# A change to a kernel

A Trainium2 kernel in Tile for eight cores. Each change is traced through the code before it is run; then its result is given, and at the end why.

## The inputs

From the reference program:

~~~python
kernel_name = 'mk_adaln_d1_jaxref_r8_272dc4'
~~~

The reference program's inputs, by name, type and shape, before any split over the cores:

~~~text
L0_attn_x: bfloat16 [8, 256, 256]
L0_attn_rms1_w: bfloat16 [256]
L0_attn_rms2_w: bfloat16 [256]
L0_attn_Wq: bfloat16 [256, 1536]
L0_attn_Wk: bfloat16 [256, 1536]
L0_attn_Wv: bfloat16 [256, 3072]
L0_attn_Wa: bfloat16 [256, 32]
L0_attn_Wb: bfloat16 [256, 32]
L0_attn_Wg: bfloat16 [256, 3072]
L0_attn_dt_bias: bfloat16 [32]
L0_attn_A_log: bfloat16 [32]
L0_attn_conv_q_w: bfloat16 [1536, 4]
L0_attn_conv_k_w: bfloat16 [1536, 4]
L0_attn_conv_v_w: bfloat16 [3072, 4]
L0_attn_gnorm_w: bfloat16 [96]
L0_attn_Wo: bfloat16 [3072, 256]
L0_attn_W1: bfloat16 [256, 704]
L0_attn_W3: bfloat16 [256, 704]
L0_attn_W2: bfloat16 [704, 256]
L0_ffn_gate_w: bfloat16 [256, 8]
L0_ffn_w1: bfloat16 [8, 256, 128]
L0_ffn_b1: bfloat16 [8, 128]
L0_ffn_w2: bfloat16 [8, 128, 256]
L0_ffn_b2: bfloat16 [8, 256]
L0_ffn_shared_w1: bfloat16 [256, 256]
L0_ffn_shared_b1: bfloat16 [256]
L0_ffn_shared_w2: bfloat16 [256, 256]
L0_ffn_shared_b2: bfloat16 [256]
L0_c: bfloat16 [8, 256]
L0_wmod: bfloat16 [256, 1536]
~~~

## The kernel

This version passes the check below.

~~~python
from contextlib import ExitStack
from concourse import bass, mybir
F32 = mybir.dt.float32
BF = mybir.dt.bfloat16
I32 = mybir.dt.int32
AF = mybir.ActivationFunctionType
ALU = mybir.AluOpType
AX = mybir.AxisListType
CORES = ("core_a", "core_b", "hbm")
T, D = 256, 256
H, DK, DV = 32, 48, 96
NG, GH = 8, 4
INTER = 704
RMS_EPS = 1e-5
L2_EPS = 1e-6
LN_EPS = 1e-5
def input_shard_spec():
    return {
        "L0_attn_x": (CORES, None, None),
        "L0_c": (CORES, None),
    }
def kernel(tc, ins, outs):
    nc = tc.nc
    out = outs[0][:, :, :]
    ins = {k: v[tuple(slice(None) for _ in v.shape)] for k, v in ins.items()}
    es = ExitStack()
    with es:
        const = es.enter_context(tc.tile_pool(name="const", bufs=1))
        work = es.enter_context(tc.tile_pool(name="work", bufs=2))
        grp = es.enter_context(tc.tile_pool(name="grp", bufs=1))
        rot = es.enter_context(tc.tile_pool(name="rot", bufs=3))
        psum = es.enter_context(tc.tile_pool(name="psum", bufs=2, space=bass.MemoryType.PSUM))
        _body(tc, nc, ins, out, const, work, grp, rot, psum)
def _body(tc, nc, ins, out, const, work, grp, rot, psum):
    NOSYNC = mybir.DependencyInfo(mybir.DependencyClass.NoSync, mybir.DependencyReason.DATA)
    V, S, G, PE = nc.vector, nc.scalar, nc.gpsimd, nc.tensor
    class Bank:
        def __init__(self, shape, dtype=F32, tag="d", bufs=4):
            self.t = psum.tile(shape, dtype, name="ps_" + tag, tag=tag, bufs=bufs)
            self.last = None
        def mm(self, o, lhsT, rhs, start=True, stop=True):
            i = PE.matmul(o, lhsT=lhsT, rhs=rhs, start=start, stop=stop, skip_group_check=True)
            self._chain(i)
        def tr(self, o, in_, ident):
            self._chain(PE.transpose(o, in_, ident))
        def _chain(self, i):
            self.first = getattr(self, "first", None) or i
            if self.last is not None:
                tc.add_manual_dep(i.ins, self.last, NOSYNC, reason="bank order")
            self.last = i.ins.name
    def rsqrt(x, n, tag, e=None):
        e = e or V
        y = work.tile([128, n], F32, name=tag + "y", tag=f"rsy{n}{tag}")
        t = work.tile([128, n], F32, name=tag + "t", tag=f"rst{n}{tag}")
        e.tensor_scalar(y[:].bitcast(I32), x.bitcast(I32), -0.5, 1597463007.0, ALU.mult, ALU.add)
        for it in range(2):
            if e is V:
                e.tensor_tensor(t[:], x, y[:], ALU.mult)
                e.scalar_tensor_tensor(t[:], t[:], -0.5, y[:], ALU.mult, ALU.mult)
                e.scalar_tensor_tensor(x if it == 1 else y[:], t[:], 1.5, y[:], ALU.add, ALU.mult)
            else:
                e.tensor_tensor(t[:], x, y[:], ALU.mult)
                e.tensor_tensor(t[:], t[:], y[:], ALU.mult)
                e.tensor_scalar(t[:], t[:], -0.5, 1.5, ALU.mult, ALU.add)
                e.tensor_tensor(x if it == 1 else y[:], t[:], y[:], ALU.mult)
    def after(i, names):
        for x in names:
            tc.add_manual_dep(i.ins, x, NOSYNC, reason="order")
    def bc(ap, shape):
        return ap.to_broadcast(shape)
    xt = const.tile([128, 2, 256], BF, name="xt")
    xt_d = ins["L0_attn_x"][0].rearrange("(a p) d -> p a d", p=128)
    wmod = grp.tile([128, 2, 1536], BF, name="wmod", tag="wmod", bufs=1)
    wmod_d = ins["L0_wmod"].rearrange("(k p) n -> p k n", p=128)
    ct = const.tile([128, 2], BF, name="ct")
    nc.scalar.dma_start(out=ct[:], in_=ins["L0_c"][0].rearrange("(k p) -> p k", p=128))
    nc.sync.dma_start(out=xt[:], in_=xt_d)
    nc.sync.dma_start(out=wmod[:, :, 0:512], in_=wmod_d[:, :, 0:512])
    rms1 = const.tile([128, 2], BF, name="rms1")
    nc.sync.dma_start(out=rms1[:], in_=ins["L0_attn_rms1_w"].rearrange("(k p) -> p k", p=128))
    wab = const.tile([128, 2, 64], BF, name="wab")
    nc.sync.dma_start(out=wab[:, :, 0:32], in_=ins["L0_attn_Wa"].rearrange("(k p) n -> p k n", p=128))
    nc.sync.dma_start(out=wab[:, :, 32:64], in_=ins["L0_attn_Wb"].rearrange("(k p) n -> p k n", p=128))
    cwqk_in = const.tile([16, 2, 2, 192], BF, name="cwqk_in")
    nc.sync.dma_start(out=cwqk_in[:, 0], in_=ins["L0_attn_conv_k_w"].rearrange("(h r c) k -> h r (c k)", r=2, c=DK))
    nc.sync.dma_start(out=cwqk_in[:, 1], in_=ins["L0_attn_conv_q_w"].rearrange("(h r c) k -> h r (c k)", r=2, c=DK))
    alog = const.tile([128, 32], BF, name="alog")
    nc.sync.dma_start(out=alog[:], in_=bc(ins["L0_attn_A_log"].unsqueeze(0), [128, 32]))
    dtb = const.tile([128, 32], BF, name="dtb")
    nc.sync.dma_start(out=dtb[:], in_=bc(ins["L0_attn_dt_bias"].unsqueeze(0), [128, 32]))
    cwv_in = const.tile([24, 512], BF, name="cwv_in")
    nc.sync.dma_start(out=cwv_in[:], in_=ins["L0_attn_conv_v_w"].rearrange("(i p) k -> i (p k)", p=128))
    wk_d = ins["L0_attn_Wk"].rearrange("(k p) n -> p k n", p=128)
    wq_d = ins["L0_attn_Wq"].rearrange("(k p) n -> p k n", p=128)
    wv_d = ins["L0_attn_Wv"].rearrange("(k p) n -> p k n", p=128)
    wg_d = ins["L0_attn_Wg"].rearrange("(k p) n -> p k n", p=128)
    wqks = [const.tile([128, 2, 2, 2, 2, 64], BF, name=f"wqk{i}") for i in range(3)]
    def group_weights(g):
        wqk = wqks[g % 3]
        wv = grp.tile([128, 2, 384], BF, name="wv", bufs=3)
        wg = grp.tile([128, 2, 384], BF, name="wg", bufs=3)
        for w, src in enumerate((wk_d, wq_d)):
            for k in range(2):
                nc.sync.dma_start(out=wqk[:, k, w, :, :, 0:48], in_=src[:, k, g * 192:(g + 1) * 192].rearrange("p (h r c) -> p h r c", r=2, c=DK))
        nc.sync.dma_start(out=wv[:], in_=wv_d[:, :, g * 384:(g + 1) * 384])
        nc.sync.dma_start(out=wg[:], in_=wg_d[:, :, g * 384:(g + 1) * 384])
        return wqk, wv, wg
    ones = const.tile([128, 128], BF, name="ones")
    V.memset(ones[:], 1.0)
    ident = const.tile([128, 128], BF, name="ident")
    G.affine_select(out=ident[:], in_=ones[:], pattern=[[1, 128]], compare_op=ALU.is_equal, fill=0.0, base=0, channel_multiplier=-1)
    for x in wqks:
        V.memset(x[:, :, :, :, :, 48:64], 0.0)
    base = grp.tile([79, 5, 128], BF, name="base", tag="X", bufs=2)
    V.memset(base[0:64, 4], -30000.0)
    V.memset(base[64:79, 4], 1.0)
    V.memset(base[0:64, 0:4], 1.0)
    V.memset(base[64:79, 0:4], 0.0)
    G.affine_select(out=base[0:64, 4], in_=base[0:64, 4], pattern=[[1, 128]], compare_op=ALU.is_ge, fill=0.0, base=-2, channel_multiplier=-2)
    G.affine_select(out=base[0:64, 0:4], in_=base[0:64, 0:4], pattern=[[0, 4], [-1, 128]], compare_op=ALU.is_ge, fill=0.0, base=1, channel_multiplier=2)
    for a in range(3):
        G.affine_select(out=base[64:76, 0:4], in_=base[64:76, 0:4], pattern=[[-1, 4], [0, 128]], compare_op=ALU.not_equal, fill=1.0, base=-4 * a, channel_multiplier=1)
    dL = grp.tile([79, 8, 2, 128], BF, name="dL", tag="BP", bufs=3)
    dR = const.tile([79, 4, 8, 2, 128], BF, name="dR", tag="dR")
    def stats2(src, tagp):
        st = work.tile([128, 2, 6], F32, name=tagp + "st", tag="lnst")
        mv = work.tile([128, 2, 2], F32, name=tagp + "mv", tag="lnmv")
        for c in range(2):
            V.bn_stats(out=st[:, c], in_=src[:, c])
            V.bn_aggr(out=mv[:, c], in_=st[:, c])
        return mv
    def ln_scale(src, tagp):
        mv = stats2(src, tagp)
        rs = work.tile([128, 2], F32, name=tagp + "rs", tag="lnrs")
        V.tensor_scalar(rs[:], mv[:, :, 1], LN_EPS, None, ALU.add)
        rsqrt(rs[:], 2, "")
        return mv, rs
    def rms_scaled(dst, src, tagp):
        mv = stats2(src, tagp)
        ms = work.tile([128, 2], F32, name=tagp + "ms", tag="lnrs")
        V.tensor_tensor(ms[:], mv[:, :, 0], mv[:, :, 0], ALU.mult)
        V.scalar_tensor_tensor(ms[:], ms[:], RMS_EPS, mv[:, :, 1], ALU.add, ALU.add)
        rsqrt(ms[:], 2, "")
        for c in range(2):
            V.tensor_scalar(dst[:, c], src[:, c], ms[:, c:c + 1], None, ALU.mult)
    def transposed(dst, src, wcol, bcol=None):
        for k in range(2):
            b = Bank([128, 256], BF)
            for c in range(2):
                b.tr(b.t[:, c * 128:(c + 1) * 128], src[:, c, k * 128:(k + 1) * 128], ident[:])
            if bcol is None:
                i = V.tensor_scalar(dst[:, k], b.t[:], wcol[:, k:k + 1], None, ALU.mult)
            else:
                i = V.tensor_scalar(dst[:, k], b.t[:], wcol[:, k:k + 1], bcol[:, k:k + 1], ALU.mult, ALU.add)
        return [i.ins.name]
    ln_mv, ln_rs = ln_scale(xt, "ln1")
    cth = work.tile([128, 2], F32, name="cth")
    S.activation(cth[:], ct[:], AF.Tanh, scale=0.5)
    V.tensor_scalar(cth[:], cth[:], 0.5, 0.5, ALU.mult, ALU.add)
    cs = work.tile([128, 2], F32, name="cs")
    V.tensor_tensor(cs[:], cth[:], ct[:], ALU.mult)
    csb = const.tile([128, 2, 128], BF, name="csb")
    V.tensor_copy(out=csb[:], in_=bc(cs[:].unsqueeze(2), [128, 2, 128]))
    mod = const.tile([128, 6, 256], F32, name="mod")
    ea = work.tile([128, 32], F32, name="ea")
    ea_i = S.activation(ea[:], alog[:], AF.Exp)
    def mod_part(i):
        b = Bank([128, 512])
        for k in range(2):
            b.mm(b.t[:], csb[:, k], wmod[:, k, i * 512:(i + 1) * 512], start=k == 0, stop=k == 1)
        V.tensor_copy(out=mod[:, 2 * i:2 * i + 2], in_=b.t[:].rearrange("p (a d) -> p a d", a=2))
    def one_plus(i):
        V.tensor_scalar(mod[:, i], mod[:, i], 1.0, None, ALU.add)
    def clamp(i):
        both = work.tile([128, 2, 256], F32, name="clamp", tag="h2", bufs=1)
        a, s = both[:, 0], both[:, 1]
        V.scalar_tensor_tensor(a, mod[:, i], -1.0, mod[:, i], ALU.mult, ALU.max)
        V.tensor_scalar(a, a, 0.25, None, ALU.max)
        V.tensor_scalar(s, mod[:, i], 0.0, 2.0, ALU.is_ge, ALU.mult)
        V.tensor_scalar(s, s, -1.0, None, ALU.add)
        V.tensor_tensor(mod[:, i], a, s, ALU.mult)
    mod_part(0)
    one_plus(1)
    for i in range(3):
        S.copy(out=dR[:, i].rearrange("p g c t -> p (g c) t"), in_=bc(base[:, i].unsqueeze(1), [79, 16, 128]))
    spl = work.tile([128, 2], F32, name="spl")
    after(S.activation(spl[:], cth[:], AF.Softplus), [ea_i.ins.name])
    gw = {0: group_weights(0)}
    cps = Bank([128, 2, 4, 16], BF)
    cwqk = const.tile([128, 16, 2, 4], BF, name="cwqk")
    V.memset(cwqk[:], 0.0)
    for w in range(2):
        for r in range(2):
            v = cwqk_in[:, w, r].rearrange("h (c k) -> h c k", k=4)
            for k in range(4):
                cps.tr(cps.t[r * 64:r * 64 + 48, w, k], v[:, :, k], ident[0:16, 0:16])
    for r in range(2):
        V.tensor_copy(out=cwqk[r * 64:r * 64 + 48], in_=cps.t[r * 64:r * 64 + 48].rearrange("p w k h -> p h w k"))
    cps = Bank([128, 4, 24], BF)
    cwv = const.tile([128, 24, 4], BF, name="cwv")
    v = cwv_in[:].rearrange("i (c k) -> i c k", k=4)
    for k in range(4):
        cps.tr(cps.t[:, k], v[:, :, k], ident[0:24, 0:24])
    V.tensor_copy(out=cwv[:], in_=cps.t[:].rearrange("p k i -> p i k"))
    h = const.tile([128, 2, 256], F32, name="h", tag="h")
    hr = work.tile([128, 2, 256], BF, name="hr", tag="ff", bufs=1)
    for c in range(2):
        V.tensor_scalar(h[:, c], xt[:, c], ln_mv[:, c, 0:1], ln_rs[:, c:c + 1], ALU.subtract, ALU.mult)
        V.tensor_tensor(h[:, c], h[:, c], mod[:, 1], ALU.mult)
        V.tensor_tensor(h[:, c], h[:, c], mod[:, 0], ALU.add)
    rms_scaled(hr, h, "r1")
    hT = const.tile([128, 2, 256], BF, name="hT")
    rms1f = const.tile([128, 2], F32, name="rms1f")
    V.tensor_copy(out=rms1f[:], in_=rms1[:])
    transposed(hT, hr, rms1f)
    onef = work.tile([128, 128], F32, name="onef", bufs=1)
    V.memset(onef[:], 1.0)
    triu = const.tile([128, 128], F32, name="triu")
    G.affine_select(out=triu[:], in_=onef[:], pattern=[[1, 128]], compare_op=ALU.is_ge, fill=0.0, base=0, channel_multiplier=-1)
    sfx = const.tile([128, 128], F32, name="sfx")
    G.affine_select(out=sfx[:], in_=onef[:], pattern=[[-1, 128]], compare_op=ALU.is_ge, fill=0.0, base=-1, channel_multiplier=1)
    blk1 = const.tile([128, 2], BF, name="blk1")
    V.memset(blk1[:], 0.0)
    V.memset(blk1[0:64, 0:1], 1.0)
    V.memset(blk1[64:128, 1:2], 1.0)
    hsel = const.tile([128, 2, 4, 128], BF, name="hsel")
    V.memset(hsel[:], 1.0)
    hv = hsel[:].rearrange("p a s (r c) -> p a s r c", r=2)
    for a in range(2):
        G.affine_select(out=hv[:, a], in_=hv[:, a], pattern=[[-4, 4], [-1, 2], [0, 64]], compare_op=ALU.is_equal, fill=0.0, base=-2 * a, channel_multiplier=1)
    st2s = [const.tile([128, 128], BF, name=f"st2_{i}") for i in range(2)]
    for x in st2s:
        V.memset(x[:], 0.0)
    wmask = const.tile([128, 5, 64], BF, name="wmask")
    V.memset(wmask[:], -1.0)
    for n in range(5):
        wm = wmask[:, n].rearrange("p (a b) -> p a b", b=1 << n)
        G.affine_select(out=wm, in_=wm, pattern=[[-(2 << n), 64 >> n], [0, 1 << n]], compare_op=ALU.is_ge, fill=0.0, base=-(1 << n), channel_multiplier=1)
        G.affine_select(out=wm, in_=wm, pattern=[[2 << n, 64 >> n], [0, 1 << n]], compare_op=ALU.is_ge, fill=0.0, base=(2 << n) - 1, channel_multiplier=-1)
        G.affine_select(out=wm, in_=wm, pattern=[[-(2 << n), 64 >> n], [-1, 1 << n]], compare_op=ALU.not_equal, fill=1.0, base=0, channel_multiplier=1)
    NPB = 4
    pbuf = [const.tile([128, 2, 259], BF, name=f"pbuf{i}") for i in range(NPB)]
    for p in pbuf:
        V.memset(p[:, :, 0:3], 0.0)
    bab = Bank([128, 2, 64])
    for c in range(2):
        for k in range(2):
            bab.mm(bab.t[:, c], hT[:, k, c * 128:(c + 1) * 128], wab[:, k], start=k == 0, stop=k == 1)
    sp = work.tile([128, 2, 32], F32, name="sp")
    sp_in = V.tensor_tensor(sp[:], bab.t[:, :, 0:32], bc(dtb[:].unsqueeze(1), [128, 2, 32]), ALU.add)
    sp_i = S.activation(sp[:], sp[:], AF.Softplus)
    beta = const.tile([128, 2, 32], F32, name="beta")
    btmp = work.tile([128, 2, 32], F32, name="btmp", bufs=1)
    V.tensor_copy(out=btmp[:], in_=bab.t[:, :, 32:64])
    V.tensor_tensor(sp[:], sp[:], bc(ea[:].unsqueeze(1), [128, 2, 32]), ALU.mult)
    after(V.tensor_copy(out=dL[:].rearrange("p g c t -> p (g c) t"), in_=bc(base[:, 4].unsqueeze(1), [79, 16, 128])), [sp_in.ins.name])
    after(V.tensor_copy(out=dR[:, 3].rearrange("p g c t -> p (g c) t"), in_=bc(base[:, 3].unsqueeze(1), [79, 16, 128])), [sp_in.ins.name])
    g3 = work.tile([128, 2, 3, 4, 8], F32, name="g3", bufs=1)
    for c in range(2):
        V.tensor_scalar(g3[:, c], bc(sp[:, c].rearrange("p (g i) -> p i g", i=4).unsqueeze(1), [128, 3, 4, 8]), -1.0, -88.0, ALU.mult, ALU.max)
    bG = Bank([96, 2, 128])
    for c in range(2):
        bG.mm(bG.t[:, c], g3[:, c].rearrange("p a i g -> p (a i g)"), triu[:])
    bcum = Bank([128, 2, 32])
    for c, m in ((0, sfx), (1, triu)):
        bcum.mm(bcum.t[:, c], m[:], g3[:, c, 0].rearrange("p i g -> p (i g)"))
    par = work.tile([96, 2, 128], BF, name="gpart", bufs=1)
    r1 = work.tile([96, 2, 128], F32, name="gr1", bufs=1)
    mid = work.tile([96, 2, 128], BF, name="gmid", bufs=1)
    V.tensor_copy(out=par[:], in_=bG.t[:])
    V.tensor_tensor(r1[:], bG.t[:], par[:], ALU.subtract)
    V.tensor_copy(out=mid[:], in_=r1[:])
    V.tensor_tensor(r1[64:96], r1[64:96], mid[64:96], ALU.subtract)
    V.tensor_copy(out=par[32:64], in_=mid[32:64])
    V.tensor_copy(out=par[64:96], in_=r1[64:96])
    npar = work.tile([96, 2, 128], BF, name="npar", bufs=1)
    npar_i = V.tensor_scalar(npar[:], par[:], -1.0, None, ALU.mult)
    for i in range(3):
        rows = slice(32 * i, 32 * i + 32)
        nc.sync.dma_start(out=dR[76 + i:77 + i].rearrange("p i g c t -> p (i g) (c t)"), in_=par[rows].rearrange("p c t -> p (c t)"))
        nc.scalar.dma_start(out=dL[64 + 4 * i:68 + 4 * i].rearrange("p g c t -> p g (c t)"), in_=npar[rows].rearrange("p c t -> p (c t)"))
    Wbuf = [[const.tile([128, 8, 128], BF, name=f"Wn{i}_{n}") for n in range(7)] for i in range(2)]
    for i in range(2):
        for n in range(7):
            after(V.tensor_copy(out=Wbuf[i][n][:], in_=bc(ident[:].unsqueeze(1), [128, 8, 128])), [npar_i.ins.name])
    ecum = const.tile([128, 2, 32], F32, name="ecum")
    cume = work.tile([128, 2, 32], F32, name="cume", bufs=1)
    V.tensor_copy(out=cume[:].rearrange("p c (g i) -> p c i g", i=4), in_=bcum.t[:].rearrange("p c (i g) -> p c i g", i=4))
    E = const.tile([128, 32, 2, 128], BF, name="E", tag="E")
    last_exp = None
    early_silu = []
    e_first = []
    def decay_group(g):
        nonlocal last_exp
        for c in range(2):
            h0 = g * GH
            b = Bank([128, 4, 128])
            b.mm(b.t[:], dL[:, g, c], dR[:, :, g, c])
            if g == 0:
                e_first.append(b.last)
            last_exp = S.activation(E[:, h0:h0 + 4, c], b.t[:], AF.Exp)
            if g == 0 and c == 0:
                after(last_exp, early_silu)
            G.affine_select(out=E[:, h0:h0 + 4, c], in_=E[:, h0:h0 + 4, c], pattern=[[0, 4], [1, 128]],
                            compare_op=ALU.is_ge, fill=0.0, base=0, channel_multiplier=-1)
    S.activation(beta[:], btmp[:], AF.Tanh, scale=0.5)
    V.tensor_scalar(beta[:], beta[:], 0.5, 0.5, ALU.mult, ALU.add)
    gw[1] = group_weights(1)
    gw[2] = group_weights(2)
    nc.sync.dma_start(out=wmod[:, :, 512:1536], in_=wmod_d[:, :, 512:1536])
    wo = const.tile([128, 24, 256], BF, name="wo")
    wo_d = ins["L0_attn_Wo"].rearrange("(i p) n -> p i n", p=128)
    for i in range(2):
        nc.sync.dma_start(out=wo[:, i * 12:(i + 1) * 12], in_=wo_d[:, i * 12:(i + 1) * 12])
    gnw = const.tile([128, 3], BF, name="gnw")
    gn_d = ins["L0_attn_gnorm_w"].unsqueeze(1)
    for i, p0, p1, c0 in ((0, 0, 96, 0), (0, 96, 128, 0), (1, 0, 64, 32), (1, 64, 128, 0), (2, 0, 32, 64), (2, 32, 128, 0)):
        nc.sync.dma_start(out=gnw[p0:p1, i:i + 1], in_=gn_d[c0:c0 + p1 - p0])
    rms2 = const.tile([128, 2], BF, name="rms2")
    nc.sync.dma_start(out=rms2[:], in_=ins["L0_attn_rms2_w"].rearrange("(k p) -> p k", p=128))
    rms2f = const.tile([128, 2], F32, name="rms2f")
    V.tensor_copy(out=rms2f[:], in_=rms2[:])
    def fold_gnorm():
        gnf = const.tile([128, 3], F32, name="gnf")
        V.tensor_copy(out=gnf[:], in_=gnw[:])
        wov = wo[:].rearrange("p (a i) n -> p a i n", i=3)
        for i in range(3):
            V.tensor_scalar(wov[:, :, i], wov[:, :, i], gnf[:, i:i + 1], None, ALU.mult)
    pcnt = [0]
    def next_p():
        pcnt[0] += 1
        return pbuf[pcnt[0] % NPB]
    oacc = const.tile([128, 2, 256], F32, name="oacc")
    st = [dict() for _ in range(NG)]
    def silu(out, in_):
        i = S.activation(out, in_, AF.Silu)
        if last_exp is None:
            after(i, [sp_i.ins.name])
            early_silu.append(i.ins.name)
        else:
            after(i, [last_exp.ins.name])
    def conv(g):
        me = st[g]
        wqk, wv, wg = gw.pop(g)
        kq = me["kq"] = grp.tile([128, 2, 8, 128], BF, name="kq", tag="kq", bufs=4)
        bss = Bank([128, 2, 4, 2], tag="s", bufs=1)
        hs = slice(g * GH, (g + 1) * GH)
        ps, pv = [None] * 2, []
        def diag(out, w, n):
            G.affine_select(out=out, in_=bc(w.unsqueeze(2), [128, n, 128]), pattern=[[0, n], [1, 128]],
                            compare_op=ALU.is_equal, fill=0.0, base=0, channel_multiplier=-1)
        def qk_project(hl):
            b = Bank([128, 2, 256], tag="pc", bufs=3)
            for w in range(2):
                for k in range(2):
                    b.mm(b.t[:, w], wqk[:, k, w, hl].rearrange("p r c -> p (r c)"), hT[:, k], start=k == 0, stop=k == 1)
            if g == 1:
                after(b.first, e_first)
            p = ps[hl] = next_p()
            S.copy(out=p[:, :, 3:259], in_=b.t[:])
        def qk_conv(hl):
            hp = g * 2 + hl
            dg = rot.tile([128, 8, 128], BF, name="dgqk", tag="dgqk", bufs=2)
            diag(dg[:], cwqk[:, hp].rearrange("p w k -> p (w k)"), 8)
            p = ps[hl]
            cb = Bank([128, 2, 256], tag="pc", bufs=3)
            for w in range(2):
                for k in range(4):
                    cb.mm(cb.t[:, w], dg[:, w * 4 + k], p[:, w, k:k + 256], start=k == 0, stop=k == 3)
            silu(kq[:, hl, 0:4].rearrange("p s t -> p (s t)"), cb.t[:].rearrange("p w t -> p (w t)"))
            sq = rot.tile([128, 4, 128], BF, name="sq", bufs=1)
            V.tensor_tensor(sq[:], kq[:, hl, 0:4], kq[:, hl, 0:4], ALU.mult)
            for s in range(4):
                bss.mm(bss.t[:, hl, s], sq[:, s], blk1[:])
        if g == 0:
            qk_project(0)
            qk_project(1)
        for hl in range(2):
            if g:
                qk_project(hl)
            qk_conv(hl)
            yield
        e = G if g else V
        rk = grp.tile([128, 2, 2, 2], F32, name="rk", bufs=2)
        V.tensor_scalar(rk[:], bss.t[:, :, 0:2].rearrange("p h c r -> p c h r"), L2_EPS, None, ALU.add)
        epsq = me["epsq"] = grp.tile([128, 2, 4], F32, name="epsq", bufs=4)
        V.tensor_scalar(epsq[:].rearrange("p c (h r) -> p c h r", r=2), bss.t[:, :, 2:4].rearrange("p h c r -> p c h r"),
                        L2_EPS, float(DK) * RMS_EPS, ALU.add, ALU.mult)
        rsqrt(rk[:].rearrange("p c h r -> p (c h r)"), 8, "rk", e)
        rkf = rk[:].rearrange("p c h r -> p c (h r)")
        brk = grp.tile([128, 2, 4], F32, name="brk", bufs=2)
        e.tensor_tensor(brk[:], beta[:, :, hs], rkf, ALU.mult)
        stp = st2s[g % 2]
        st2 = stp[:, 0:16].rearrange("p (s h) -> p s h", s=4)
        e.tensor_tensor(st2[:, 0:2], brk[:], rkf, ALU.mult)
        e.tensor_tensor(st2[:, 2], st2[:, 1], ecum[:, 1, hs], ALU.mult)
        e.tensor_copy(out=st2[:, 3], in_=ecum[:, 1, hs])
        vt = me["vt"] = grp.tile([128, 2, 384], BF, name="vt", bufs=3)
        gt = me["gt"] = grp.tile([128, 2, 384], BF, name="gt", bufs=3)
        def v_project():
            for js in ((0, 1), (2,)):
                b = Bank([128, 2, 256], tag="pc", bufs=3)
                for w, j in enumerate(js):
                    for k in range(2):
                        b.mm(b.t[:, w], wv[:, k, j * 128:(j + 1) * 128], hT[:, k], start=k == 0, stop=k == 1)
                p = next_p()
                S.copy(out=p[:, 0:len(js), 3:259], in_=b.t[:, 0:len(js)])
                pv.extend(p[:, w] for w in range(len(js)))
        def scales_turned():
            bst = Bank([128, 128], BF, tag="pc", bufs=3)
            bst.tr(bst.t[:], stp[:], ident[:])
            st2T = grp.tile([128, 128], BF, name="st2T", bufs=2)
            V.tensor_copy(out=st2T[:], in_=bst.t[:])
            return st2T
        def qk_scale(hl, st2T):
            b = Bank([128, 4, 128], tag="pc", bufs=3)
            for s in range(4):
                b.mm(b.t[:, s], hsel[:, hl, s], st2T[:])
            V.tensor_tensor(kq[:, hl, 4:6], kq[:, hl, 0:2], b.t[:, 0:2], ALU.mult)
            V.tensor_tensor(kq[:, hl, 6:8], kq[:, hl, 1:4:2], b.t[:, 2:4], ALU.mult)
        def v_scale():
            for c in range(2):
                vv = vt[:, c].rearrange("p (h v) -> p h v", v=DV)
                G.tensor_tensor(vv, vv, bc(brk[:, c].unsqueeze(2), [128, 4, DV]), ALU.mult)
        if g == 0:
            t2 = scales_turned()
            for hl in range(2):
                qk_scale(hl, t2)
            yield
        dvs = []
        for j in range(3):
            dv = rot.tile([128, 4, 128], BF, name="dgv", tag="dgv", bufs=4)
            diag(dv[:], cwv[:, g * 3 + j], 4)
            dvs.append(dv)
        v_project()
        yield
        for c in range(2):
            cb = Bank([128, 384], tag="pc", bufs=3)
            for j in range(3):
                for k in range(4):
                    cb.mm(cb.t[:, j * 128:(j + 1) * 128], pv[j][:, c * 128 + k:c * 128 + k + 128], dvs[j][:, k], start=k == 0, stop=k == 3)
            if g == 0:
                after(cb.first, e_first)
            silu(vt[:, c], cb.t[:])
            yield
        for c in range(2):
            b = Bank([128, 384], tag="pc", bufs=3)
            for k in range(2):
                b.mm(b.t[:], hT[:, k, c * 128:(c + 1) * 128], wg[:, k], start=k == 0, stop=k == 1)
            silu(gt[:, c], b.t[:])
        if g + 3 < NG:
            gw[g + 3] = group_weights(g + 3)
        yield
        if g == 0:
            v_scale()
            yield
            return
        t2 = scales_turned()
        v_scale()
        yield
        for hl in range(2):
            qk_scale(hl, t2)
            yield
    def delta(g):
        me = st[g]
        kq, vt, gt, epsq = me["kq"], me["vt"], me["gt"], me["epsq"]
        hs = slice(g * GH, (g + 1) * GH)
        X = grp.tile([128, 8, 128], BF, name="X", bufs=2)
        Y = grp.tile([128, 8, 128], BF, name="Y", bufs=3)
        idv = ident[:].rearrange("p (a w) -> p a w", w=2)
        id0, id1 = (bc(idv[:, :, w].unsqueeze(1), [128, 8, 64]) for w in range(2))
        G.tensor_copy(out=X[:, :, 1::2], in_=id1)
        G.tensor_copy(out=Y[:, :, 0::2], in_=id0)
        BP = grp.tile([128, GH, 2, 2, 128], BF, name="BP", tag="BP", bufs=3)
        for hl in range(2):
            for r in range(2):
                b = Bank([128, 2, 2, 128])
                for c in range(2):
                    b.mm(b.t[:, c], kq[r * 64:(r + 1) * 64, hl, c], kq[r * 64:(r + 1) * 64, hl, 2 + c:6:2])
                hh = 2 * hl + r
                V.tensor_tensor(BP[:, hh], b.t[:], bc(E[:, g * GH + hh].unsqueeze(2), [128, 2, 2, 128]), ALU.mult)
            bd = BP[:, 2 * hl:2 * hl + 2].rearrange("p h c w t -> p (h c) w t")[:, :, 1]
            G.affine_select(out=bd, in_=bd, pattern=[[0, 4], [1, 128]], compare_op=ALU.not_equal, fill=1.0, base=0, channel_multiplier=-1)
            yield
        parts = [slice(0, 4), slice(4, 8)] if g == NG - 1 else [slice(0, 8)]
        pcopy = V.tensor_copy if g == 0 else S.copy
        for n in range(7):
            bsz = 1 << n
            nb = 64 // bsz
            Wn = Wbuf[g % 2][n]
            def half(t, which, q=slice(None)):
                return t.rearrange("p q (a w b) -> p q a w b", w=2, b=bsz)[:, q, :, which]
            def flat(t, q=slice(None)):
                return t[:, q].rearrange("p q (a b) -> p q a b", b=bsz)
            b = Bank([128, 8, 64])
            for qs in parts:
                nq = qs.stop - qs.start
                for q in range(qs.start, qs.stop):
                    rhs = idv[:, :, 0].unsqueeze(2) if n == 0 else half(X[:], 0, q)
                    b.mm(b.t[:, q].rearrange("p (a b) -> p a b", b=bsz), BP[:, q // 2, q % 2, 1], rhs)
                if n < 5:
                    V.tensor_tensor(half(Wn[:], 0, qs), flat(b.t[:], qs), bc(wmask[:, n].rearrange("p (a b) -> p a b", b=bsz).unsqueeze(1), [128, nq, nb, bsz]), ALU.mult)
                else:
                    for a in range(nb):
                        rows = slice((2 * a + 1) * bsz, (2 * a + 2) * bsz)
                        S.activation(half(Wn[:], 0, qs)[rows, :, a], flat(b.t[:], qs)[rows, :, a], AF.Copy, scale=-1.0)
            if n == 0:
                for qs in parts:
                    pcopy(out=X[:, qs, 0::2], in_=Wn[:, qs, 0::2])
            elif n < 6:
                bx = Bank([128, 8, 64])
                for qs in parts:
                    for q in range(qs.start, qs.stop):
                        bx.mm(bx.t[:, q].rearrange("p (a b) -> p a b", b=bsz), Y[:, q], half(Wn[:], 0, q))
                    if n < 5:
                        pcopy(out=half(X[:], 0, qs), in_=flat(bx.t[:], qs))
                    else:
                        for a in range(nb):
                            r2 = slice((2 * a + 1) * bsz, (2 * a + 2) * bsz)
                            pcopy(out=half(X[:], 0, qs)[r2, :, a], in_=flat(bx.t[:], qs)[r2, :, a])
            by = Bank([128, 8, 64])
            for qs in parts:
                for q in range(qs.start, qs.stop):
                    rhs = idv[:, :, 1].unsqueeze(2) if n == 0 else half(Y[:], 1, q)
                    by.mm(by.t[:, q].rearrange("p (a b) -> p a b", b=bsz), Wn[:, q], rhs)
                if n < 5:
                    if n in (0, 4):
                        V.tensor_copy(out=half(Y[:], 1, qs), in_=flat(by.t[:], qs))
                    else:
                        pcopy(out=half(Y[:], 1, qs), in_=flat(by.t[:], qs))
                else:
                    for a in range(nb):
                        r1 = slice(2 * a * bsz, (2 * a + 1) * bsz)
                        V.tensor_copy(out=half(Y[:], 1, qs)[r1, :, a], in_=flat(by.t[:], qs)[r1, :, a])
            yield
        dl = grp.tile([128, 2, 4, DV], BF, name="dl", bufs=2)
        b = Bank([128, 4, DV])
        for q in range(4):
            b.mm(b.t[:, q], Y[:, q * 2], vt[:, 0, q * DV:(q + 1) * DV])
        S.copy(out=dl[:, 0], in_=b.t[:])
        bk = Bank([128, 2, 128], BF)
        for hl in range(2):
            bk.tr(bk.t[:, hl], kq[:, hl, 0], ident[:])
        kt = grp.tile([128, 4, 64], BF, name="kt", bufs=2)
        V.tensor_tensor(kt[:], bk.t[:].rearrange("p h (r c) -> p (h r) c", c=64), bc(ecum[:, 0, hs].unsqueeze(2), [128, 4, 64]), ALU.mult)
        S1 = grp.tile([128, 2, 2, DV], BF, name="S1", bufs=2)
        G.memset(S1[:].bitcast(F32), 0.0)
        og = grp.tile([128, 2, 384], BF, name="og", bufs=2)
        oss = grp.tile([128, 2, 4], F32, name="oss", bufs=2)
        ogT = me["ogT"] = grp.tile([128, 3, 2, 128], BF, name="ogT", bufs=2)
        fast = g >= NG - 2
        last = g == NG - 1
        def outputs(c):
            b = Bank([128, 4, DV])
            for q in range(4):
                if c == 1 and q % 2 == 0:
                    b.mm(b.t[:, q:q + 2], kq[:, q // 2, 7], S1[:, q // 2], start=True, stop=False)
                b.mm(b.t[:, q], BP[:, q, c, 0], dl[:, c, q], start=c == 0, stop=True)
            osq = work.tile([128, 4, DV], BF, name="osq")
            S.activation(osq[:], b.t[:], AF.Square)
            V.tensor_reduce(oss[:, c], osq[:], AX.X, ALU.add)
            V.tensor_tensor(og[:, c], b.t[:].rearrange("p q v -> p (q v)"), gt[:, c], ALU.mult)
        def normed(cs):
            x = oss[:, cs].rearrange("p c h -> p (c h)")
            V.scalar_tensor_tensor(oss[:, cs], oss[:, cs], 1.0 / DV, epsq[:, cs], ALU.mult, ALU.add)
            rsqrt(x, 4 * (cs.stop - cs.start), "o", V if fast else G)
            for c in range(cs.start, cs.stop):
                ogv = og[:, c].rearrange("p (h v) -> p h v", v=DV)
                (V if fast else G).tensor_tensor(ogv, ogv, bc(oss[:, c].unsqueeze(2), [128, 4, DV]), ALU.mult)
        def turned(cs):
            b = Bank([128, 3, 2, 128], BF)
            for c in range(cs.start, cs.stop):
                for i in range(3):
                    b.tr(b.t[:, i, c], og[:, c, i * 128:(i + 1) * 128], ident[:])
            S.copy(out=ogT[:, :, cs], in_=b.t[:, :, cs])
        def projected(cs):
            gs = (g,) if fast else (g - 1, g) if g % 2 == 1 else ()
            n = 3 * len(gs)
            if n:
                b = Bank([128, 2, 256])
                for c in range(cs.start, cs.stop):
                    for i in range(n):
                        b.mm(b.t[:, c], st[gs[i // 3]]["ogT"][:, i % 3, c], wo[:, gs[0] * 3 + i], start=i == 0, stop=i == n - 1)
                    V.tensor_tensor(oacc[:, c], (h if g == 1 else oacc)[:, c], b.t[:, c], ALU.add)
        c0, c1, c01 = slice(0, 1), slice(1, 2), slice(0, 2)
        yield
        b = Bank([128, 2, 2 * DV])
        for hl in range(2):
            b.mm(b.t[:, hl], kt[:, 2 * hl:2 * hl + 2].rearrange("p r c -> p (r c)"), dl[:, 0, 2 * hl:2 * hl + 2].rearrange("p r v -> p (r v)"))
        V.tensor_copy(out=S1[0:64, :, 0], in_=b.t[0:64, :, 0:DV])
        S.copy(out=S1[64:128, :, 1], in_=b.t[64:128, :, DV:2 * DV])
        if last:
            outputs(0)
        yield
        rhs1 = grp.tile([128, 384], BF, name="rhs1", bufs=2)
        b = Bank([128, 2, 2 * DV])
        for hl in range(2):
            b.mm(b.t[:, hl], kq[:, hl, 6], S1[:, hl].rearrange("p r v -> p (r v)"))
        V.tensor_tensor(rhs1[:], vt[:, 1], b.t[:].rearrange("p q v -> p (q v)"), ALU.subtract)
        if last:
            normed(c0)
        yield
        b = Bank([128, 4, DV])
        for q in range(4):
            b.mm(b.t[:, q], Y[:, q * 2 + 1], rhs1[:, q * DV:(q + 1) * DV])
        S.copy(out=dl[:, 1], in_=b.t[:])
        if last:
            turned(c0)
            yield
            outputs(1)
            yield
            projected(c0)
            live.append(ffn(0))
            normed(c1)
            yield
            turned(c1)
            yield
            projected(c1)
            live.append(ffn(1))
            yield
            return
        yield
        outputs(0)
        outputs(1)
        yield
        normed(c01)
        yield
        if not fast:
            yield
        turned(c01)
        yield
        projected(c01)
        yield
    modT = const.tile([128, 2, 2], F32, name="modT")
    def late_mod():
        for i in (2, 5):
            b = Bank([128, 256])
            for k in range(2):
                b.mm(b.t[:], csb[:, k], wmod[:, k, i * 256:(i + 1) * 256], start=k == 0, stop=k == 1)
            V.tensor_copy(out=mod[:, i], in_=b.t[:])
            yield
        b = Bank([128, 2, 2])
        for i in range(2):
            for d in range(2):
                for k in range(2):
                    c0 = (3 + i) * 256 + d * 128
                    b.mm(b.t[:, i, d:d + 1], wmod[:, k, c0:c0 + 128], csb[:, k, 0:1], start=k == 0, stop=k == 1)
        V.tensor_copy(out=modT[:], in_=b.t[:])
        V.tensor_scalar(modT[:, 1], modT[:, 1], 1.0, None, ALU.add)
        clamp(2)
        clamp(5)
        yield
        V.tensor_tensor(w2[:], w2[:], bc(mod[:, 2].unsqueeze(1), [128, 6, 256]), ALU.mult)
        yield
        nc.sync.dma_start(out=we2[:, 0:8], in_=ins["L0_ffn_w2"].rearrange("e p n -> p e n"))
        nc.sync.dma_start(out=we2[:, 8:10], in_=ins["L0_ffn_shared_w2"].rearrange("(e p) n -> p e n", p=128))
        yield
        for _ in range(6):
            yield
        for e in range(0, 10, 5):
            V.tensor_tensor(we2[:, e:e + 5], we2[:, e:e + 5], bc(mod[:, 5].unsqueeze(1), [128, 5, 256]), ALU.mult)
            yield
        V.tensor_tensor(b2[:], b2[:], mod[:, 5], ALU.mult)
        yield
    first = conv(0)
    next(first)
    next(first)
    after(S.activation(ecum[:], cume[:], AF.Exp), early_silu)
    decay_group(0)
    next(first)
    lead = delta(0)
    decay_group(1)
    next(lead)
    decay_group(2)
    next(lead)
    decay_group(3)
    decay_group(4)
    next(lead)
    decay_group(5)
    decay_group(6)
    decay_group(7)
    next(lead)
    late = const.tile([128, 8192], BF, name="late", tag="dR")
    w13 = late[:, 0:3072].rearrange("p (w k n) -> p w k n", w=2, k=2)
    V.memset(w13[:, :, :, INTER:768], 0.0)
    nc.sync.dma_start(out=w13[:, 0, :, 0:INTER], in_=ins["L0_attn_W1"].rearrange("(k p) n -> p k n", p=128))
    nc.sync.dma_start(out=w13[:, 1, :, 0:INTER], in_=ins["L0_attn_W3"].rearrange("(k p) n -> p k n", p=128))
    gwt = const.tile([128, 2, 8], BF, name="gwt")
    nc.sync.dma_start(out=gwt[:], in_=ins["L0_ffn_gate_w"].rearrange("(k p) n -> p k n", p=128))
    late1 = late[:, 4096:8192]
    we1 = late1[:, 0:2560].rearrange("p (k e n) -> p k e n", k=2, e=10)
    w2 = late1[:, 2560:4096].rearrange("p (i n) -> p i n", i=6)
    for k in range(2):
        nc.sync.dma_start(out=we1[:, k, 0:8], in_=ins["L0_ffn_w1"].rearrange("e (k p) n -> k p e n", p=128)[k])
        nc.sync.dma_start(out=we1[:, k, 8:10], in_=ins["L0_ffn_shared_w1"].rearrange("(k p) (e n) -> k p e n", p=128, n=128)[k])
    nc.sync.dma_start(out=w2[:, 0:5], in_=ins["L0_attn_W2"][0:640].rearrange("(i p) n -> p i n", p=128))
    V.memset(w2[64:128, 5], 0.0)
    nc.sync.dma_start(out=w2[0:64, 5], in_=ins["L0_attn_W2"][640:704])
    b1in = const.tile([128, 128], BF, name="b1in")
    V.memset(b1in[:], 0.0)
    nc.sync.dma_start(out=b1in[0:8], in_=ins["L0_ffn_b1"][:, :])
    nc.sync.dma_start(out=b1in[8:10], in_=ins["L0_ffn_shared_b1"].rearrange("(e n) -> e n", n=128))
    b2 = const.tile([128, 256], BF, name="b2")
    V.memset(b2[:], 0.0)
    nc.sync.dma_start(out=b2[0:8], in_=ins["L0_ffn_b2"][:, :])
    nc.sync.dma_start(out=b2[8:9], in_=ins["L0_ffn_shared_b2"].unsqueeze(0))
    gatep = [const.tile([128, 128], BF, name=f"gatep{c}") for c in range(2)]
    for x in gatep:
        V.memset(x[:], 0.0)
        V.memset(x[:, 8:9], 1.0)
    def ffn(c):
        tok = slice(c * 128, (c + 1) * 128)
        def scale1(src, eps, rms):
            st = work.tile([128, 6], F32, name="lnst1")
            mv = work.tile([128, 2], F32, name="lnmv1")
            rs = work.tile([128, 1], F32, name="lnrs1")
            V.bn_stats(out=st[:], in_=src)
            V.bn_aggr(out=mv[:], in_=st[:])
            if rms:
                V.tensor_tensor(rs[:], mv[:, 0:1], mv[:, 0:1], ALU.mult)
                V.scalar_tensor_tensor(rs[:], rs[:], eps, mv[:, 1:2], ALU.add, ALU.add)
            else:
                V.tensor_scalar(rs[:], mv[:, 1:2], eps, None, ALU.add)
            rsqrt(rs[:], 1, "")
            return mv, rs
        def turn(dst, src, w, sh=None):
            b = Bank([128, 2, 128], BF)
            for k in range(2):
                b.tr(b.t[:, k], src[:, k * 128:(k + 1) * 128], ident[:])
            for k in range(2):
                if sh is None:
                    V.tensor_scalar(dst[:, k], b.t[:, k], w[:, k:k + 1], None, ALU.mult)
                else:
                    V.tensor_scalar(dst[:, k], b.t[:, k], w[:, k:k + 1], sh[:, k:k + 1], ALU.mult, ALU.add)
        _, rs = scale1(oacc[:, c], RMS_EPS, True)
        ff = work.tile([128, 256], BF, name="ffc")
        V.tensor_scalar(ff[:], oacc[:, c], rs[:], None, ALU.mult)
        ffT = work.tile([128, 2, 128], BF, name="ffTc")
        turn(ffT, ff, rms2f)
        V.tensor_tensor(x1[:, c], oacc[:, c], mod[:, 2], ALU.mult)
        V.tensor_tensor(x1[:, c], x1[:, c], xt[:, c], ALU.add)
        yield
        for i0 in range(0, 6, 2):
            b = Bank([128, 2, 2, 128], tag="pc", bufs=3)
            for j in range(2):
                i = i0 + j
                for w in range(2):
                    for k in range(2):
                        b.mm(b.t[:, w, j], w13[:, w, k, i * 128:(i + 1) * 128], ffT[:, k], start=k == 0, stop=k == 1)
            sl = work.tile([128, 2, 128], BF, name="sl")
            S.activation(sl[:], b.t[:, 0], AF.Silu)
            V.tensor_tensor(hid[:, i0:i0 + 2, tok], sl[:], b.t[:, 1], ALU.mult)
            if i0 == 2:
                yield
        yield
        b = Bank([128, 256])
        for i in range(6):
            b.mm(b.t[:], hid[:, i, tok], w2[:, i], start=i == 0, stop=i == 5)
        V.tensor_tensor(x1[:, c], x1[:, c], b.t[:], ALU.add)
        yield
        mv, rs = scale1(x1[:, c], LN_EPS, False)
        h2b = work.tile([128, 256], BF, name="h2c")
        V.tensor_scalar(h2b[:], x1[:, c], mv[:, 0:1], rs[:], ALU.subtract, ALU.mult)
        h2T = work.tile([128, 2, 128], BF, name="h2Tc")
        turn(h2T, h2b, modT[:, 1], modT[:, 0])
        yield
        bl = Bank([128, 8])
        for k in range(2):
            bl.mm(bl.t[:], h2T[:, k], gwt[:, k], start=k == 0, stop=k == 1)
        lg = work.tile([128, 8], F32, name="lg")
        V.tensor_copy(out=lg[:], in_=bl.t[:])
        top = work.tile([128, 8], F32, name="top")
        V.max(out=top[:], in_=lg[:])
        th = work.tile([128, 1], F32, name="th")
        V.tensor_tensor(th[:], top[:, 0:1], top[:, 1:2], ALU.subtract)
        S.activation(th[:], th[:], AF.Tanh, scale=0.5)
        ehs = []
        for e0 in (0, 4, 8):
            ne = min(4, 10 - e0)
            b = Bank([128, 4, 128], tag="pc", bufs=3)
            for j in range(ne):
                for k in range(2):
                    b.mm(b.t[:, j], we1[:, k, e0 + j], h2T[:, k], start=k == 0, stop=False)
                b.mm(b.t[:, j], b1in[:], bc(ident[:, e0 + j:e0 + j + 1], [128, 128]), start=False, stop=True)
            S.activation(he[:, e0:e0 + ne, tok], b.t[:, 0:ne], AF.Gelu)
        p2 = work.tile([128, 1], F32, name="p2")
        V.tensor_scalar(p2[:], th[:], -0.5, 0.5, ALU.mult, ALU.add)
        ga = work.tile([128, 8], F32, name="ga")
        V.tensor_scalar(ga[:], lg[:], top[:, 0:1], th[:], ALU.is_ge, ALU.mult)
        V.tensor_scalar(ga[:], ga[:], p2[:], None, ALU.add)
        gates = gatep[c]
        V.scalar_tensor_tensor(gates[:, 0:8], lg[:], top[:, 1:2], ga[:], ALU.is_ge, ALU.mult)
        yield
        bt = Bank([128, 128], BF)
        bt.tr(bt.t[:], gates[:], ident[:])
        gT = work.tile([128, 128], BF, name="gT")
        V.tensor_copy(out=gT[:], in_=bt.t[:])
        for e0 in (0, 4):
            bg = Bank([128, 4, 128])
            for j in range(4):
                bg.mm(bg.t[:, j], bc(gates[:, e0 + j:e0 + j + 1], [128, 128]), ident[:])
            V.tensor_tensor(he[:, e0:e0 + 4, tok], he[:, e0:e0 + 4, tok], bg.t[:], ALU.mult)
        yield
        b = Bank([128, 256])
        b.mm(b.t[:], gT[:], b2[:], start=True, stop=False)
        for e in (8, 9, 0, 1, 2, 3, 4, 5, 6, 7):
            b.mm(b.t[:], he[:, e, tok], we2[:, e], start=False, stop=e == 7)
        mine = const.tile([128, 256], BF, name=f"mine{c}")
        V.tensor_tensor(mine[:], b.t[:], x1[:, c], ALU.add)
        yield
        with tc.collective(replica_groups=[list(range(8))], shared_outs=[every[c]], sems=1) as cc:
            (recv,) = cc.sems
            cc.remote_dma_broadcast_einops(every[c], mine[:], remote_sem=recv, repeat="R p f -> S p R f")
            cc.wait_inc(recv, 16, acquire=[every[c]])
        nc.sync.dma_start(out=out[:, tok].rearrange("r p d -> p r d"), in_=every[c])
        yield
    conv_at = {1: 0, 2: 6, 3: 12, 4: 18, 5: 24, 6: 29, 7: 33}
    delta_at = {1: 8, 2: 14, 3: 20, 4: 26, 5: 32, 6: 37, 7: 41}
    live = [lead, first]
    slot = 0
    extra = late_mod()
    while True:
        live += [conv(g) for g, at in conv_at.items() if at == slot]
        live += [delta(g) for g, at in delta_at.items() if at == slot]
        if slot == 6:
            fold_gnorm()
        if slot == 18:
            live.append(extra)
        if slot == 22:
            we2 = grp.tile([128, 10, 256], BF, name="we2", tag="wmod", bufs=1)
        if slot == 48:
            x1 = const.tile([128, 2, 256], F32, name="x1", tag="h")
            tail = const.tile([128, 8192], BF, name="tail", tag="E")
            hid = tail[:, 6656:8192].rearrange("p (i t) -> p i t", i=6)
            he = tail[:, 4096:6656].rearrange("p (e t) -> p e t", e=10)
            every = [tail[:, c * 2048:(c + 1) * 2048].rearrange("p (r f) -> p r f", r=8) for c in range(2)]
        if not live:
            break
        for x in list(live):
            if next(x, live) is live:
                live.remove(x)
        slot += 1
~~~

## The check

Each version is built for the chip and then run in the instruction-level simulator with its race detector on. The run must end, and the outputs must be finite and agree with the reference within bounds. A version can fail by a data race, a semaphore race, a deadlock, NaN or inf, wrong values, a read of memory that it has not written, or a refusal by the build. The simulator fills memory that was never written with NaN and refuses most reads of bytes that still belong to an earlier tile. Tile gives a tile its slot at its first write; tiles of one tag take their slots in the order in which the code first writes them, while other ready work may be reordered; a deadlock over slots is found when the kernel is built.

## Change 1, to the kernel above

~~~diff
--- before.py
+++ after.py
@@ -34,6 +34,7 @@
 def _body(tc, nc, ins, out, const, work, grp, rot, psum):
     NOSYNC = mybir.DependencyInfo(mybir.DependencyClass.NoSync, mybir.DependencyReason.DATA)
     V, S, G, PE = nc.vector, nc.scalar, nc.gpsimd, nc.tensor
+    seen = []
     class Bank:
         def __init__(self, shape, dtype=F32, tag="d", bufs=4):
             self.t = psum.tile(shape, dtype, name="ps_" + tag, tag=tag, bufs=bufs)
@@ -45,6 +46,7 @@
             self._chain(PE.transpose(o, in_, ident))
         def _chain(self, i):
             self.first = getattr(self, "first", None) or i
+            seen.append(i.ins.name)
             if self.last is not None:
                 tc.add_manual_dep(i.ins, self.last, NOSYNC, reason="bank order")
             self.last = i.ins.name
@@ -277,15 +279,12 @@
     npar_i = V.tensor_scalar(npar[:], par[:], -1.0, None, ALU.mult)
     for i in range(3):
         rows = slice(32 * i, 32 * i + 32)
-        nc.sync.dma_start(out=dR[76 + i:77 + i].rearrange("p i g c t -> p (i g) (c t)"), in_=par[rows].rearrange("p c t -> p (c t)"))
-        nc.scalar.dma_start(out=dL[64 + 4 * i:68 + 4 * i].rearrange("p g c t -> p g (c t)"), in_=npar[rows].rearrange("p c t -> p (c t)"))
+        row_in = nc.sync.dma_start(out=dR[76 + i:77 + i].rearrange("p i g c t -> p (i g) (c t)"), in_=par[rows].rearrange("p c t -> p (c t)"))
+        nc.gpsimd.dma_start(out=dL[64 + 4 * i:68 + 4 * i].rearrange("p g c t -> p g (c t)"), in_=npar[rows].rearrange("p c t -> p (c t)"))
     Wbuf = [[const.tile([128, 8, 128], BF, name=f"Wn{i}_{n}") for n in range(7)] for i in range(2)]
-    for i in range(2):
-        for n in range(7):
-            after(V.tensor_copy(out=Wbuf[i][n][:], in_=bc(ident[:].unsqueeze(1), [128, 8, 128])), [npar_i.ins.name])
     ecum = const.tile([128, 2, 32], F32, name="ecum")
     cume = work.tile([128, 2, 32], F32, name="cume", bufs=1)
-    V.tensor_copy(out=cume[:].rearrange("p c (g i) -> p c i g", i=4), in_=bcum.t[:].rearrange("p c (i g) -> p c i g", i=4))
+    cume_i = V.tensor_copy(out=cume[:].rearrange("p c (g i) -> p c i g", i=4), in_=bcum.t[:].rearrange("p c (i g) -> p c i g", i=4))
     E = const.tile([128, 32, 2, 128], BF, name="E", tag="E")
     last_exp = None
     early_silu = []
@@ -310,19 +309,15 @@
     nc.sync.dma_start(out=wmod[:, :, 512:1536], in_=wmod_d[:, :, 512:1536])
     wo = const.tile([128, 24, 256], BF, name="wo")
     wo_d = ins["L0_attn_Wo"].rearrange("(i p) n -> p i n", p=128)
-    for i in range(2):
-        nc.sync.dma_start(out=wo[:, i * 12:(i + 1) * 12], in_=wo_d[:, i * 12:(i + 1) * 12])
     gnw = const.tile([128, 3], BF, name="gnw")
     gn_d = ins["L0_attn_gnorm_w"].unsqueeze(1)
-    for i, p0, p1, c0 in ((0, 0, 96, 0), (0, 96, 128, 0), (1, 0, 64, 32), (1, 64, 128, 0), (2, 0, 32, 64), (2, 32, 128, 0)):
-        nc.sync.dma_start(out=gnw[p0:p1, i:i + 1], in_=gn_d[c0:c0 + p1 - p0])
     rms2 = const.tile([128, 2], BF, name="rms2")
     nc.sync.dma_start(out=rms2[:], in_=ins["L0_attn_rms2_w"].rearrange("(k p) -> p k", p=128))
     rms2f = const.tile([128, 2], F32, name="rms2f")
     V.tensor_copy(out=rms2f[:], in_=rms2[:])
-    def fold_gnorm():
+    def fold_gnorm(point):
         gnf = const.tile([128, 3], F32, name="gnf")
-        V.tensor_copy(out=gnf[:], in_=gnw[:])
+        after(V.tensor_copy(out=gnf[:], in_=gnw[:]), point)
         wov = wo[:].rearrange("p (a i) n -> p a i n", i=3)
         for i in range(3):
             V.tensor_scalar(wov[:, :, i], wov[:, :, i], gnf[:, i:i + 1], None, ALU.mult)
@@ -665,21 +660,35 @@
     first = conv(0)
     next(first)
     next(first)
+    fill = bc(ident[:].unsqueeze(1), [128, 8, 128])
+    for n in range(2):
+        after(V.tensor_copy(out=Wbuf[0][n][:], in_=fill), [cume_i.ins.name])
+    for n in range(2, 6):
+        after(S.copy(out=Wbuf[0][n][:], in_=fill), early_silu)
+    for n in range(5):
+        G.tensor_copy(out=Wbuf[1][n][:], in_=fill)
     after(S.activation(ecum[:], cume[:], AF.Exp), early_silu)
     decay_group(0)
+    decay_group(1)
+    decay_group(2)
     next(first)
+    V.tensor_copy(out=Wbuf[0][6][:], in_=fill)
+    decay_group(3)
     lead = delta(0)
-    decay_group(1)
     next(lead)
-    decay_group(2)
+    decay_group(4)
+    decay_group(5)
     next(lead)
-    decay_group(3)
-    decay_group(4)
-    next(lead)
-    decay_group(5)
     decay_group(6)
     decay_group(7)
+    for n in range(5, 7):
+        after(V.tensor_copy(out=Wbuf[1][n][:], in_=fill), [last_exp.ins.name])
     next(lead)
+    next(lead)
+    for i in range(2):
+        after(nc.sync.dma_start(out=wo[:, i * 12:(i + 1) * 12], in_=wo_d[:, i * 12:(i + 1) * 12]), [row_in.ins.name])
+    for i, p0, p1, c0 in ((0, 0, 96, 0), (0, 96, 128, 0), (1, 0, 64, 32), (1, 64, 128, 0), (2, 0, 32, 64), (2, 32, 128, 0)):
+        nc.sync.dma_start(out=gnw[p0:p1, i:i + 1], in_=gn_d[c0:c0 + p1 - p0])
     late = const.tile([128, 8192], BF, name="late", tag="dR")
     w13 = late[:, 0:3072].rearrange("p (w k n) -> p w k n", w=2, k=2)
     V.memset(w13[:, :, :, INTER:768], 0.0)
@@ -823,7 +832,7 @@
         live += [conv(g) for g, at in conv_at.items() if at == slot]
         live += [delta(g) for g, at in delta_at.items() if at == slot]
         if slot == 6:
-            fold_gnorm()
+            fold_gnorm(seen[-1:])
         if slot == 18:
             live.append(extra)
         if slot == 22:
~~~

### Trace

1. The hunks, in order.
 - `seen = []` is a new Python list in `_body`.
 - `_chain` appends each PE instruction's name to it.
 - The `dR` row DMAs keep the sync queue and are bound to `row_in`. The `dL` row DMAs move from the scalar queue to the gpsimd queue. The 14 V fills of `Wbuf` are removed. The `cume` copy gets the name `cume_i`.
 - The DMAs into `wo` (2) and `gnw` (6) are removed from their early place. `fold_gnorm` takes `point` and hangs the `gnf` copy on it.
 - The opening sequence gains `Wbuf` fills on V, S and G. The calls of `decay_group`, `first` and `lead` are reordered. The `wo` and `gnw` DMAs come back after the last `next(lead)`.
 - Slot 6 calls `fold_gnorm(seen[-1:])`.
 No tile, shape or pool tag is added; the "d" banks (4) are taken in a new order.

2. `seen.append(i.ins.name)` runs for each matmul and transpose. It stores strings only, and `seen` is in scope because `Bank` is nested in `_body`. The existing `self.last = i.ins.name` uses the same attribute. Closed.

3. The `dL` DMA is now issued from GpSimd. Is it legal there? Source `npar[rows]` is BF [32, 256] and destination `dL[64 + 4 * i:68 + 4 * i]` is BF, 4 partitions of 8 by 256, so 8192 elements on each side. There is no cast, no transpose and no PSUM; the Trainium skill's DMA page ties transposes, not plain copies, to the SP and ACT queues. The partition step is only in dim 0 on each side. Row order: source row is (i g) with g innermost, destination partition is i and then g, so row 8i+g lands in head i, group g, as before.

4. Does the write order on `dL` hold? V first copies `base[:, 4]` over all 79 partitions, then the DMA overwrites rows 64 to 75, then `decay_group` reads `dL[:, g, c]` on PE. Those are a write after a write and a read after a write on one tile, and Tile derives both waits from the accesses whichever queue issues the DMA. The DVE port lock can only delay SWDGE descriptors, not change bytes. Closed as timing only.

5. Coverage of `Wbuf`. Set 0: `range(2)` on V gives 0 and 1, `range(2, 6)` on S gives 2 to 5, and `Wbuf[0][6]` is filled on V. Set 1: `range(5)` on G gives 0 to 4, and `range(5, 7)` on V gives 5 and 6. All 14 are filled once, each over its full [128, 8, 128].

6. Does each fill precede its first use in the code? `lead = delta(0)` is made after `Wbuf[0][6]` is filled. Its first two trips yield in the `hl` loop. The third trip does n=0, writing `half(Wn[:], 0, qs)` of `Wbuf[0][0]`; the fourth does n=1. So set 0 is whole before any partial write. Set 1 is first touched by delta(1), which starts at slot 8. The half that is never rewritten, and for n of 5 and 6 the unaddressed rows, hold the identity from these fills; a fill that followed the partial write would have destroyed it, and none does.

7. Are the fill operands legal? `fill` is a step-0 view of `ident`, all SBUF BF. G copies SBUF to SBUF, as `G.tensor_copy(out=X[:, :, 1::2], in_=id1)` also does; S takes a plain copy. `ident` was written near the top. No PSUM operand reaches G. Closed.

8. Trips of the generators. `first`: two `next`, then one, so three as before. Its third trip reads `ecum`, in `e.tensor_tensor(st2[:, 2], st2[:, 1], ecum[:, 1, hs], ALU.mult)`, and the ecum Exp is still traced before it. `lead`: one after group 3, one after group 5, then two; four, as before. The slot schedule after that is therefore unchanged.

9. Is `E` written before it is read? Delta(0) trips 1 and 2 read `E[:, g * GH + hh]`, heads 0 to 3, from `decay_group(0)`, traced earlier. Groups 0 to 7 are each called once: 0, 1, 2, then 3, then 4, 5, then 6, 7. All finish before `late`, which takes the "dR" slot, is written. That slot frees when the last decay matmul has read `dR`. Closed.

10. Can the "d" banks deadlock? Each decay bank is released by its Exp on S. For group 0, c=0, that Exp waits by order for `early_silu`, two silus that use "pc" banks and were traced before. Groups 1 and 2 now queue four more "d" banks ahead of the third trip of `first`, which takes only "pc" banks for its transposes and scales. Group 3 comes before delta(0)'s banks. No Exp waits on anything traced after it, and every bank's reader is traced before the next claim that needs its slot. No cycle.

11. `last_exp` and the silus. The third trip of conv(0) ends at `yield` after `qk_scale`, before any `silu`, and delta has none. So the later silus still see the Exp of group 7, and `early_silu` still holds two names when the S fills, ecum and group 0 use it. These edges all point backwards in trace order.

12. New edges across engines: V fills of `Wbuf[1][5]` and `[6]` after `last_exp` (S), and the `gnf` copy on V after `seen[-1:]` (PE). Could NoSync edges lose a needed wait? They state order only; the data waits come from the accesses to `ident`, `Wbuf` and `gnw`. Could they close a cycle? Both targets are traced earlier: group 7's Exp, and the last PE instruction of slot 5. That instruction's ancestors are all earlier than `gnf`, and `gnf` and the first write of `Wbuf[1][5]` own their tags. No path leads back.

13. `wo` and `gnw` now load after the fourth `next(lead)`. The first readers are in `fold_gnorm` at slot 6, through `gnf` and `wov`. PE reads `wo` in `projected`, where g=0 gives `gs = ()`, so delta(1), begun at slot 8, is first. `gnw` coverage: column 0 rows 0-96 and 96-128, column 1 rows 0-64 and 64-128, column 2 rows 0-32 and 32-128; complete.

14. `after(dma, [row_in.ins.name])`: `row_in` is the i=2 DMA on the same sync queue, traced far earlier. The `late` DMAs behind `wo` wait for decay matmuls, whose row inputs were queued before. Nothing on sync is put ahead of something it needs. `group_weights(1)` and `(2)` stay before.

15. Names: the body loops reuse `n` and `i`, but `rsqrt`, `delta` and `fold_gnorm` bind their own. `fill`, `cume_i` and `row_in` are fresh; `fill=0.0` is a keyword and unaffected. Memory does not grow.

16. Weighing: no fault was found. The riskiest new access is the GpSimd-issued DMA into `dL` rows 64 to 75, read by `b.mm(b.t[:], dL[:, g, c], dR[:, :, g, c])`; it closes on Tile's tracked dependency on `dL` and a plain same-dtype copy. The second is the cross-engine order edges, which all point backwards. The forecast is a pass.

Verdict before the run: it passes the check (chance of passing: 88 in 100).

### Result

The version passed the check.

## Why change 1 passed

A near version read memory that it had not written, or went out of bounds:

~~~text
concourse.bass_interp.WorkerFailure: Worker process crashed during simulation: 1 (exit code 1), 2 (exit code 1), 3 (exit code 1), 4 (exit code 1), 5 (exit code 1), 6 (exit code 1), 7 (exit code 1), 8 (exit code 1)
Worker 1 raised ValueError: npar_354: access pattern [[2048, 12], [1, 2048]] at element offset 0, with 2-byte elements, spans bytes [0, 4096) of each partition, counted from the tensor's first byte there, but the tensor's bytes there are [0, 512). On trn2 a run past the end does not wrap into the next partition: it lands on whatever is allocated after the tensor in the same one. Keep the access inside the tensor, or allocate one tensor that covers the whole range
[cut]
~~~

From that version to this one:

~~~diff
--- before.py
+++ after.py
@@ -278,6 +278,8 @@
     npar = work.tile([96, 2, 128], BF, name="npar", bufs=1)
     npar_i = V.tensor_scalar(npar[:], par[:], -1.0, None, ALU.mult)
-    row_in = nc.sync.dma_start(out=dR[76:79].rearrange("p i g c t -> p (i g) (c t)"), in_=par[:].rearrange("(p q) c t -> p q (c t)", p=3))
-    nc.scalar.dma_start(out=dL[64:76].rearrange("p g c t -> p g (c t)"), in_=npar[:].rearrange("(p g) c t -> p g (c t)", g=8))
+    for i in range(3):
+        rows = slice(32 * i, 32 * i + 32)
+        row_in = nc.sync.dma_start(out=dR[76 + i:77 + i].rearrange("p i g c t -> p (i g) (c t)"), in_=par[rows].rearrange("p c t -> p (c t)"))
+        nc.gpsimd.dma_start(out=dL[64 + 4 * i:68 + 4 * i].rearrange("p g c t -> p g (c t)"), in_=npar[rows].rearrange("p c t -> p (c t)"))
     Wbuf = [[const.tile([128, 8, 128], BF, name=f"Wn{i}_{n}") for n in range(7)] for i in range(2)]
     ecum = const.tile([128, 2, 32], F32, name="ecum")
~~~

The place where it could most easily have broken is the refill of rows 64 to 75 of `dL` and rows 76 to 78 of `dR` from `npar` and `par`. This version keeps `rows = slice(32 * i, 32 * i + 32)`, and the sources are `par[rows].rearrange("p c t -> p (c t)")` and `npar[rows].rearrange("p c t -> p (c t)")`: in each, dim 0 steps one partition over 32 rows and the only later dim is 256 contiguous elements, 512 bytes, inside the tensor's row.

The near version's single `dL` DMA used `npar[:].rearrange("(p g) c t -> p g (c t)", g=8)`. There the 8 groups are partitions in a non-leading dim. The message prints the merged form `[[2048, 12], [1, 2048]]`: 4096 bytes counted in each partition, against 512 owned. The message says that a run past the end does not wrap into the next partition, and the Trainium skill's SBUF and DMA pages give the rule: the partition comes from dim 0 alone. The `par` source with `p=3` has the same form; the message names only `npar`.

The loop stands in the passing kernel too; this change moves only the `dL` DMA to GpSimd, a plain BF copy. The moved `Wbuf` fills precede the first partial write of each buffer, and `wo` and `gnw` are loaded in the code before `fold_gnorm(seen[-1:])` reads them.

The trace in hindsight. Step 3 decided the access: it checked that the source of the `dL` DMA is 32 rows of 256 elements with the partition step only in dim 0, which is the point the near version broke. Steps 5, 6 and 13 close the moved fills and loads.

Step 10 is true where it says the third trip of `first` "takes only "pc" banks for its transposes and scales": that trip begins with the `bss` reads, and `bss` is an "s" bank, already claimed, so the no-cycle finding stands. Step 11 is true at "delta has none": delta calls no `silu`. No step of the trace was found false.

The result settles the doubts over the new order edges and bank order for the build and simulator; a chip run is not run.

To carry over. When SBUF row DMAs are merged or moved to another queue, check that each SBUF side steps partitions in dim 0 alone and that its later dims stay inside the tensor's bytes per partition.
